# A change to a kernel

A Trainium2 kernel in raw Bass. Each change is traced through the code before it is run; then its result is given, and at the end why.

## The inputs

From the reference program:

~~~python
kernel_name = 'mk_sandwich_d1_jaxref_r4_d31c33'
~~~

The reference program's inputs, by name, type and shape:

~~~text
L0_attn_x: float32 [1, 2048, 1024]
L0_attn_Wq: float32 [1024, 1024]
L0_attn_Wkv: float32 [1024, 512]
L0_attn_Wo: float32 [1024, 1024]
L0_attn_bo: float32 [1024]
L0_ffn_gate_Wq: int32 [2752, 512]
L0_ffn_up_Wq: int32 [2752, 512]
L0_ffn_down_Wq: int32 [1024, 1376]
L0_ffn_gate_scale: float32 [2752, 16]
L0_ffn_gate_zero: float32 [2752, 16]
L0_ffn_up_scale: float32 [2752, 16]
L0_ffn_up_zero: float32 [2752, 16]
L0_ffn_down_scale: float32 [1024, 43]
L0_ffn_down_zero: float32 [1024, 43]
~~~

## The kernel

This version passes the check below. Parts that the changes do not touch are left out, as marked.

~~~python
from contextlib import ExitStack
import concourse.bass as bass
from concourse import mybir
P = 128
BANK = 512
F32, F16, BF16, I32 = mybir.dt.float32, mybir.dt.float16, mybir.dt.bfloat16, mybir.dt.int32
ALU = mybir.AluOpType
ACT = mybir.ActivationFunctionType
AX = mybir.AxisListType
# ... lines 10 to 15 stand in the diff
CS = 64.0
HS = 16.0
MS = QS * QS
MASKED = -1.0e30
LEAST = -3.0e38
def build_constants(nc, ident, identb, causal, ones, sem):
    zeroed, made = sem("consts_zeroed"), sem("consts_made")
    with nc.Block() as block:
# ... lines 24 to 34 left out
                                    pattern=[[-1, P]], channel_multiplier=1).then_inc(made, 1)
class RowNorm:
    def __init__(self, nc, ctx, sem, name, in_scale, out_scale):
        self.nc = nc
        self.keep, self.root_scale = in_scale ** -2, (in_scale / out_scale) ** 2
        sb = lambda n, s: ctx.enter_context(nc.sbuf_tensor(f"{name}_{n}", s, F32))
        self.stats, self.mv = sb("stats", [P, 2, 2, 6]), sb("mv", [P, 2, 2])
        self.var, self.root, self.rstd = sb("var", [P, 2]), sb("root", [P, 2]), sb("rstd", [P, 2])
# ... lines 43 to 49 stand in the diff
            rows = source(s)
            half = rows.shape[-1] // 2
            nc.vector.bn_stats(self.stats[:, s, 0, :], rows[:, 0:half])
            nc.vector.bn_stats(self.stats[:, s, 1, :], rows[:, half:]).then_inc(self.stats_done, 1)
        dve.wait_ge(self.stats_done, 2 * r + 2)
        dve.sem_inc(self.stats_seen, 1)
        for s in range(2):
            nc.vector.bn_aggr(self.mv[:, s, :], self.stats[:, s, :, :]).then_inc(self.aggr_done, 1)
        dve.wait_ge(self.aggr_done, 2 * r + 2)
        nc.vector.tensor_scalar(self.var[:], self.mv[:, :, 1], self.keep, EPS, ALU.mult, ALU.add
                                ).then_inc(self.var_done, 1)
        dve.wait_ge(self.root_done, r + 1)
# ... lines 62 to 69 stand in the diff
                                  ).then_inc(self.root_done, 1)
def project_qk(nc, x, wq, wkv, ident, x_hi, x_lo, w_hi, w_lo, wv_hi, wv_lo, qk_hi, qk_lo, sem):
    T, D = x.shape
    KC = D // P
    QK = qk_hi.shape[0]
    NB, TILES, COLS = T // BANK, BANK // P, QK // P
    VC = wv_hi.shape[2]
    RING = 5
# ... lines 78 to 81 left out
    x_loaded = [sem(f"b_x_loaded{s}") for s in range(TILES)]
    w_loaded = [sem(f"b_w_loaded{s}") for s in range(WBUF)]
    w_cut_hi, w_cut_lo = sem("b_w_cut_hi"), sem("b_w_cut_lo")
    norm_done, turned, x_cut_hi, x_cut_lo = (sem("b_" + n) for n in ("norm_done", "turned", "x_cut_hi", "x_cut_lo"))
    product, hi_done, lo_done = sem("b_product"), sem("b_hi_done"), sem("b_lo_done")
# ... lines 87 to 89 left out
    with ExitStack() as ctx:
        sb = lambda n, s, d=F32: ctx.enter_context(nc.sbuf_tensor("b_" + n, s, d))
        X, XN = sb("x", [P, TILES, D]), sb("xn", [P, TILES, D])
# ... lines 93 to 102 left out
        def of_kind(ap, kind):
            return ap.rearrange("p (g two d) -> p two g d", two=2, g=GROUPS)[:, kind]
        def columns(w, wv, i, kind):
            return (wv[:, i, :] if kind else w[:, i, D:D + VC]).rearrange("p (g d) -> p g d", g=GROUPS)
        def tile(x, b, s):
            return x[:, :, bass.ds((TILES * b + s) * P, P)]
        def all_blocks(eng, body):
            body(0, first=True, last=False)
            with eng.Fori(1, NB - 1) as b:
                body(b, first=False, last=False)
            body(NB - 1, first=False, last=True)
        @block.sync
        def _(sp):
            def load_tile(b, s):
                sp.dma_start(X[:, s, :], x[bass.ds((TILES * b + s) * P, P), :]).then_inc(x_loaded[s], 16)
            def body(b, first, last):
                if not last:
                    for s in range(TILES):
                        sp.wait_ge(norm_done, TILES * b + s + 1)
# ... lines 122 to 142 left out
        def _(pe):
            def turn(b, s):
                pe.wait_ge(norm_done, TILES * b + s + 1)
# ... lines 146 to 150 left out
                for c in range(KC):
                    last = nc.tensor.transpose(turned_rows(b, s)[:, c * P:(c + 1) * P], XN[:, s, c * P:(c + 1) * P], ident[:])
# ... lines 153 to 160 left out
            def body(b, first, last):
                pe.wait_ge(x_cut_lo, TILES * b + TILES)
                if first:
                    for k in range(KC):
                        pe.wait_ge(w_cut_lo, 3 * k + 3)
                        for c in range(RING):
                            done = column_chunk(b, c, k)
                            if k == KC - 1:
                                done.then_inc(product, 1)
                for c in range(COLS):
                    if not (first and c < RING):
                        pe.wait_ge(lo_done, COLS * b + c + 1 - RING)
                        for k in range(KC):
                            done = column_chunk(b, c, k)
                        done.then_inc(product, 1)
# ... lines 176 to 181 left out
        def _(act):
# ... lines 183 to 186 left out
            def body(b, first, last):
                for c in range(COLS):
                    if not (first and c < RING):
                        act.wait_ge(hi_stored[c % RING], 16 * (2 * b + c // RING))
                    act.wait_ge(product, COLS * b + c + 1)
# ... lines 192 to 202 left out
            for i in range(KC):
                act.wait_ge(w_loaded[i % WBUF], 32 * (i // WBUF) + 32)
                nc.scalar.activation(w_hi[:, i, 0:D], W[:, i % WBUF, 0:D], ACT.Copy, scale=WS).then_inc(w_cut_hi, 1)
                for kind in range(2):
                    nc.scalar.activation(columns(w_hi, wv_hi, i, kind), of_kind(W[:, i % WBUF, D:], kind),
# ... lines 208 to 210 left out
        def _(dve):
            def normalise_pair(b, pair):
                at = 2 * pair
                norm.on_vector(dve, 2 * b + pair, lambda s: dve.wait_ge(x_loaded[at + s], 16 * b + 16),
                               lambda s: X[:, at + s, :], lambda s: XN[:, at + s, :], norm_done)
            def cut_tile(b, s):
                dve.wait_ge(x_cut_hi, TILES * b + s + 1)
                nc.vector.tensor_tensor(tile(x_lo, b, s), turned_rows(b, s).rearrange("p (c t) -> p c t", t=P),
                                        tile(x_hi, b, s), ALU.subtract).then_inc(x_cut_lo, 1)
            def body(b, first, last):
                for c in range(COLS):
                    if not (first and c < RING):
                        dve.wait_ge(lo_stored[c % RING], 16 * (2 * b + c // RING))
                    dve.wait_ge(hi_done, COLS * b + c + 1)
                    nc.vector.scalar_tensor_tensor(LO[:, c % RING, :], PS[:, c % RING, :], out_scale,
                                                   HI[:, c % RING, :], ALU.mult, ALU.subtract).then_inc(lo_done, 1)
# ... lines 227 to 235 left out
            for i in range(KC):
                dve.wait_ge(w_cut_hi, 3 * i + 3)
                nc.vector.scalar_tensor_tensor(w_lo[:, i, 0:D], W[:, i % WBUF, 0:D], WS, w_hi[:, i, 0:D],
                                               ALU.mult, ALU.subtract).then_inc(w_cut_lo, 1)
                for kind in range(2):
                    nc.vector.scalar_tensor_tensor(
                        columns(w_lo, wv_lo, i, kind), of_kind(W[:, i % WBUF, D:], kind), WS, columns(w_hi, wv_hi, i, kind),
                        ALU.mult, ALU.subtract).then_inc(w_cut_lo, 1)
            all_blocks(dve, body)
def attend(nc, x_hi, x_lo, wv_hi, wv_lo, qk_hi, qk_lo, v_sb, ident, identb, causal, ones, c_hi, c_lo, sem):
    T = qk_hi.shape[1]
    D = c_hi.shape[1] * P
    HD = D // HEADS
    NT, NB, REP = T // P, T // BANK, HEADS // GROUPS
    TPB = BANK // P
    STACK = 3 * HD
    RING = 5
# ... lines 253 to 264 left out
    STEPS = len(steps)
# ... lines 266 to 288 left out
    for b in range(NB):
        first, last = first_of[b], last_of[b]
# ... lines 291 to 318 left out
    with ExitStack() as ctx:
        sb = lambda n, s, d=F32: ctx.enter_context(nc.sbuf_tensor("c_" + n, s, d))
# ... lines 321 to 332 left out
        def prob(g, s, lo, hi):
            slot = REP * ((STEPS * g + s) % RING)
# ... lines 335 to 381 left out
        def _(pe):
            def visit(g, v):
                buf, parts = g % 2, visits[v]
                diagonal = [(t, u, w, at) for t, u, w, at in parts if u == t // TPB]
                def buffer_free(half):
                    if g or v:
                        pe.wait_ge(maxed, 2 * (VISITS * g + v) - 1 + half)
# ... lines 389 to 394 left out
                for half in range(2):
                    if not diagonal:
                        buffer_free(half)
                    for h in (2 * half, 2 * half + 1):
                        rows = slice(h * HD, (h + 1) * HD)
# ... lines 400 to 444 left out
            def sums_after(g, s):
                for n, (b, a, c, half, place) in enumerate(sums):
# ... lines 447 to 452 left out
                    else:
                        pe.wait_ge(added, 2 * (len(pairs) * g + pairs.index((a, c))) + half + 1)
# ... lines 455 to 472 left out
            halves = [(i, half) for i in range(NT) for half in range(2)]
# ... lines 474 to 549 left out
        def _(dve):
            def visit(g, v):
                for half in range(2):
                    heads = slice(2 * half, 2 * half + 2)
                    dve.wait_ge(unit_done, 2 * (VISITS * g + v) + half + 1)
# ... lines 555 to 558 left out
            def join_maxima(g, b):
# ... lines 560 to 563 left out
                nc.vector.tensor_reduce(NEGMAX[:, :], MAXES[:, g % 2, b, :, :, 0:b + 1]
                                        .rearrange("p h t u -> p (h t) u"),
                                        AX.X, ALU.max, negate=True).then_inc(max_done, 1)
# ... lines 567 to 581 left out
            def invert_piece(g, b, i):
# ... lines 583 to 586 left out
                else:
# ... lines 588 to 592 left out
                    nc.vector.transpose(R[:, :], RT[:].rearrange("p (c o) -> p c o", o=1)
                                        .broadcast_to([P, BANK // HD, HD])).then_inc(spread, 1)
# ... lines 595 to 617 left out
        def _(pool):
            def cut_context(g, b):
# ... lines 620 to 625 left out
                nc.gpsimd.tensor_tensor(CN[:, :], C[:, b % 2, :], R[:], ALU.mult).then_inc(normed, 1)
# ... lines 627 to 629 left out
                nc.gpsimd.tensor_tensor(c_lo[:, g, at], CN[:, :], c_hi[:, g, at], ALU.subtract
                                        ).then_inc(ctx_lo_done, 1)
            def add(g, a, c, lo, hi, shift):
                one, two = prob(g, a, lo, hi), prob(g, c, lo + shift, hi + shift)
                return nc.gpsimd.tensor_tensor(one, one, two, ALU.add)
            def add_pair(g, a, c):
                pool.wait_ge(pv_done, STEPS * g + a + 1)
                pool.wait_ge(exp_done, REP * (STEPS * g + c + 1))
                if len(steps[c][1]) == 1:
                    for half in range(2):
                        add(g, a, c, half * HALF, (half + 1) * HALF, 0).then_inc(added, 1)
# ... lines 641 to 647 left out
            for g in range(GROUPS):
                for a, c in pairs:
                    b = steps[a][0]
                    if a == first_of[b]:
                        for earlier, of in cut_at.get(b, []):
                            if g + earlier >= 0:
                                cut_context(g + earlier, of)
# ... lines 655 to 657 left out
def project_context(nc, c_hi, c_lo, wo, bo, x, x1_dram, ident, x2_hi, x2_lo, sem):
    KC, T = c_hi.shape[1], c_hi.shape[2]
    D = KC * P
# ... lines 661 to 663 left out
    x_loaded, x1_stored = [sem(f"d_x_loaded{s}") for s in range(2)], [sem(f"d_x1_stored{s}") for s in range(2)]
    y_product, y_read, y_normed, x1_done = sem("d_y_product"), sem("d_y_read"), sem("d_y_normed"), sem("d_x1_done")
    norm_done, turned, hi_done, lo_done = sem("d_norm_done"), sem("d_turned"), sem("d_hi_done"), sem("d_lo_done")
    with ExitStack() as ctx:
        sb = lambda n, s, d=F32: ctx.enter_context(nc.sbuf_tensor("d_" + n, s, d))
        WO, BO = sb("wo", [P, 2, D]), sb("bo", [P, D])
        wo_hi, wo_lo = sb("wo_hi", [P, KC, D], F16), sb("wo_lo", [P, KC, D], F16)
        X, Y, X1, XN = (sb(n, [P, 2, D]) for n in ("x", "y", "x1", "xn"))
# ... lines 672 to 675 left out
        raw = [t[:, s, :] for t in (WO, XN, X1, Y) for s in range(2)]
# ... lines 677 to 681 left out
        def _(sp):
            def load_rows(i):
                for s in range(2):
                    sp.dma_start(X[:, s, :], x[tokens(i, s), :]).then_inc(x_loaded[s], 16)
            def store_rows(i):
                for s in range(2):
                    sp.wait_ge(x1_done, 2 * i + s + 1)
                    sp.dma_start(x1_dram[tokens(i, s), :], X1[:, s, :]).then_inc(x1_stored[s], 16)
            for k in range(KC):
                sp.dma_start(raw[k], wo[k * P:(k + 1) * P, :]).then_inc(wo_loaded[k], 16)
            sp.dma_start(BO[:], bo.rearrange("(o n) -> o n", o=1).broadcast_to([P, D])).then_inc(bo_loaded, 16)
# ... lines 693 to 700 left out
        def _(pe):
# ... lines 702 to 708 left out
            def product(i, s):
# ... lines 710 to 713 left out
            def turn(i):
                for s in range(2):
                    pe.wait_ge(norm_done, 2 * i + s + 1)
                    for c in range(KC):
                        last = nc.tensor.transpose(XT[:, s, c * P:(c + 1) * P], XN[:, s, c * P:(c + 1) * P],
# ... lines 719 to 726 left out
            product(1, 0)
            product(1, 1)
            with pe.Fori(2, PAIRS) as i:
                product(i, 0)
                turn(i - 2)
                product(i, 1)
# ... lines 733 to 735 left out
        def _(dve):
            def read_product(i, s):
                dve.wait_ge(y_product, 2 * i + s + 1)
                nc.vector.scalar_tensor_tensor(Y[:, s, :], YP[:, s, :], 1.0 / (CS * WS), BO[:],
                                               ALU.mult, ALU.add).then_inc(y_read, 1)
            def cut_turned(i):
                for s in range(2):
                    dve.wait_ge(hi_done, 2 * i + s + 1)
                    nc.vector.tensor_tensor(x2_lo[:, :, tokens(i, s)], XT[:, s, :].rearrange("p (c t) -> p c t", t=P),
                                            x2_hi[:, :, tokens(i, s)], ALU.subtract).then_inc(lo_done, 1)
            def body(i, first=False, last=False):
                read_product(i, 1)
                y_norm.on_vector(dve, i, lambda s: dve.wait_ge(y_read, 2 * i + s + 1),
                                 lambda s: Y[:, s, :], lambda s: Y[:, s, :], y_normed)
                if not first:
                    cut_turned(i - 1)
                if not last:
# ... lines 753 to 760 stand in the diff
                                               ALU.mult, ALU.subtract).then_inc(wo_cut_lo, 1)
            dve.wait_ge(bo_loaded, 16)
            read_product(0, 0)
            body(0, first=True)
            with dve.Fori(1, PAIRS - 1) as i:
                body(i)
            body(PAIRS - 1, last=True)
# ... lines 768 to 786 left out
        def _(pool):
            def residual(i, first):
                for s in range(2):
                    if not first:
                        pool.wait_ge(x1_stored[s], 16 * i)
                    pool.wait_ge(x_loaded[s], 16 * i + 16)
                    pool.wait_ge(y_normed, 2 * i + s + 1)
                    nc.gpsimd.tensor_tensor(X1[:, s, :], X[:, s, :], Y[:, s, :], ALU.add).then_inc(x1_done, 1)
# ... lines 795 to 797 left out
def gate_and_up(nc, x2_hi, x2_lo, quantised, wd_hi, wd_lo, h_hi, h_lo, sem):
    KC, T = x2_hi.shape[1], x2_hi.shape[2]
    D = KC * P
    NB = T // BANK
    inter = quantised[0][0].shape[1]
    FULL, REST = inter // P, inter % P
    RUN = QGROUP // 2
    JC = D // 2 // P
    assert FULL % 4 == 1 and REST == QGROUP and NB == 4 and D == 2 * BANK and JC == 4
    GATE, UP, DOWN = range(3)
# ... lines 808 to 810 left out
    pairs = [("gate", 0), ("up", 0), ("rest", FULL), ("gate", 2), ("up", 2)]
    pairs += [(kind, c) for c in range(4, FULL - 1, 2) for kind in ("gate", "up")] + [("both", FULL - 1)]
# ... lines 813 to 821 left out
    downs = [(m, half) for m in range(FULL // 2 + 2) for half in range(2)]
# ... lines 823 to 828 left out
    for u in units:
# ... lines 830 to 834 left out
        for place in places:
            number = sum(1 for t in tasks if t[2] == DOWN)
            if number < len(downs):
                down_in.setdefault(u, []).append(number)
                put(u, (None, place, DOWN, number))
    assert sum(1 for t in tasks if t[2] == DOWN) == len(downs)
    unit_of = {k: u for u, ks in beside.items() for k in ks}
    down_task = [k for k, t in enumerate(tasks) if t[2] == DOWN]
# ... lines 843 to 892 left out
    def rows_of_words(task):
        _, _, kind, at = task
        if kind != DOWN or downs[at][0] < FULL // 2:
            return P, 2
        return (P, 1) if downs[at][0] == FULL // 2 else (REST, 1)
    def unpacks(task):
# ... lines 899 to 901 left out
        return [(slice(0, 3 * RUN), 0, False), (slice(3 * RUN, P), 0, True)] if n == P else [(slice(0, REST), 0, True)]
    def down_loads(number):
        m = downs[number][0]
        if m < FULL // 2:
            return [(0, P, m * P)]
        if m == FULL // 2:
            return [(0, 3 * RUN, m * P), (3 * RUN, RUN, m * P)]
# ... lines 909 to 915 stand in the diff
                   (3, 0): [(1, 0), (1, 1)], (3, 1): [(1, 2), (1, 3)]}
    T_MADE = 3 * 2 * JC
    raw_loaded = [sem(f"e_raw_loaded{s}") for s in range(2)]
    unpacked, shifted, scaled, summed = (sem(f"e_{n}") for n in ("unpacked", "shifted", "scaled", "summed"))
    cut_hi, cut_lo = sem("e_cut_hi"), sem("e_cut_lo")
    down_hi, down_lo, down_hi_stored, down_lo_stored = (
        sem(f"e_down_{n}") for n in ("hi", "lo", "hi_stored", "lo_stored"))
    product, copied, joined, silu_done = (sem(f"e_{n}") for n in ("product", "copied", "joined", "silu_done"))
# ... lines 924 to 928 left out
    with ExitStack() as ctx:
        sb = lambda n, s, d=F32: ctx.enter_context(nc.sbuf_tensor("e_" + n, s, d))
# ... lines 931 to 934 left out
        t_hi, t_lo = (sb(n, [P, 2, 3, JC, BANK], F16) for n in ("t_hi", "t_lo"))
# ... lines 936 to 948 left out
        def rows_of(x, p, half, block_of):
            tok = slice((2 * p + block_of) * BANK, (2 * p + block_of + 1) * BANK)
            return x[:, half * JC:(half + 1) * JC, tok]
        def b_of(p, half, block_of):
            return rows_of(x2_hi, p, half, block_of), rows_of(x2_lo, p, half, block_of)
# ... lines 954 to 959 left out
        def t_no(p, i, j):
            return 3 * (JC * p + j) + i if i < 4 else T_MADE + JC * p + j + 1
        def t_made_no(p, i, j):
            return 2 * (JC * p + j) + i if i < 3 else 2 * 2 * JC + JC * p + j + 1
        def height(q):
            return REST if role(q) == "rest" else P
# ... lines 966 to 972 left out
        def tile_of(u, name):
            if not fast(u[0]):
                return bank(u, name), product, product_no[u + (name,)]
            return summed_in(u, name), joined, join_no[u + (name,)]
        @block.sync
        def _(sp):
            def load(k):
                slot = k % 2
                if k >= 2:
                    sp.wait_ge(scaled, k - 1)
                _, _, kind, at = tasks[k]
                if kind == DOWN:
                    words, scales, zeros = quantised[DOWN]
                    half = downs[at][1]
                    cols = slice(half * BANK, (half + 1) * BANK)
                    for first, n, row in down_loads(at):
                        g = row // RUN
# ... lines 990 to 997 stand in the diff
                    sp.dma_start(RAW[:, slot, :].rearrange("p (j i) -> p j i", j=JC),
# ... lines 999 to 1006 stand in the diff
                        into = slice(of * REST, (of + 1) * REST)
# ... lines 1008 to 1019 stand in the diff
                c = 2 * m if planes == 2 else FULL - 1 + m - FULL // 2
                cols = slice(half * BANK, (half + 1) * BANK)
                for buf, done, dram, stored in ((DH, down_hi, wd_hi, down_hi_stored), (DL, down_lo, wd_lo, down_lo_stored)):
                    sp.wait_ge(done, number + 1)
                    sp.dma_start(dram[c * P:c * P + n * planes, cols].rearrange("(c p) d -> p c d", c=planes),
                                 buf[0:n, 0:planes, :]).then_inc(stored, 16)
            for k in range(AT_START + 2):
                load(k)
            for u in units:
                for k in beside.get(u, []):
                    if k + 2 < len(tasks):
                        load(k + 2)
# ... lines 1032 to 1034 left out
                for name in hs(q):
                    i = h_no[u + (name,)] - 1
                    c, half = output(q, name)
                    n = height(q)
                    at = slice((2 * p + half) * BANK, (2 * p + half + 1) * BANK)
# ... lines 1040 to 1049 left out
        def _(pe):
# ... lines 1051 to 1057 left out
            def quarter(u, name, slot, rows, first, last):
                out, (xh, xl), s = bank(u, name), rows, u[0] % 2
                for j in range(JC):
                    wh, wl = (w[:, s, slot, j * P:(j + 1) * P] for w in (w_hi, w_lo))
                    nc.tensor.matmul(out, wh, xh[:, j, :], start=(first and j == 0), stop=False)
                    nc.tensor.matmul(out, wh, xl[:, j, :], start=False, stop=False)
                    done = nc.tensor.matmul(out, wl, xh[:, j, :], start=False, stop=(last and j == JC - 1))
                return done
            def plain(u):
                q, p = u
                for name in products(q):
                    bank_free(u, name)
                    row, col = (0, int(name) - 1) if len(name) == 1 else (int(name[0]) - 1, int(name[1]) - 1)
                    if row:
                        pe.wait_ge(cut_lo, cut_no[q, "W2"])
                    quarter(u, name, (A11, S3)[row], b_of(p, 0, col), True, False)
                    quarter(u, name, (A12, A22)[row], b_of(p, 1, col), False, True).then_inc(product, 1)
            def strassen(u):
# ... lines 1076 to 1079 left out
                for name, weights, slot, rows in steps:
# ... lines 1081 to 1083 left out
                    if q == PLAIN and name == "P6":
                        pe.wait_ge(t_cut_lo, t_no(p, 3, JC - 1))
                    if q == PLAIN and name == "P4":
                        pe.wait_ge(t_cut_lo, t_no(p, 4, JC - 1))
                    quarter(u, name, slot, rows, True, True).then_inc(product, 1)
# ... lines 1089 to 1092 left out
        def _(dve):
            def unpack(k):
                slot, (q, i, kind, at) = k % 2, tasks[k]
# ... lines 1096 to 1098 left out
                dve.wait_ge(raw_loaded[slot], loaded_by(k))
                for part, plane, odd in unpacks(tasks[k]):
                    if odd:
                        last = nc.vector.tensor_scalar(NIBBLES[part, plane, :], RAW[part, slot, :], 15, None,
                                                       ALU.bitwise_and)
                    else:
                        last = nc.vector.tensor_scalar(NIBBLES[part, plane, :], RAW[part, slot, :], 4, 15,
# ... lines 1106 to 1109 left out
                earlier = [t[3] for t in tasks[:k] if t[2] == DOWN and t[1] == i]
# ... lines 1111 to 1113 left out
                nc.vector.tensor_tensor(W[0:n, i, 0:planes, :], NIBBLES[0:n, 0:planes, :],
                                        ZEROS[0:n, slot, :].unsqueeze(1).broadcast_to([n, planes, BANK]),
                                        ALU.subtract).then_inc(shifted, 1)
            def cut_down(number):
# ... lines 1118 to 1122 left out
                nc.vector.scalar_tensor_tensor(DL[0:n, 0:planes, :], W[0:n, i, 0:planes, :], WS, DH[0:n, 0:planes, :],
                                               ALU.mult, ALU.subtract).then_inc(down_lo, 1)
            def cut(q, name):
                dve.wait_ge(cut_hi, cut_no[q, name])
                (lo, of), (hi, _) = cut_of(name, q, w_lo), cut_of(name, q, w_hi)
                nc.vector.scalar_tensor_tensor(lo, of, GS, hi, ALU.mult, ALU.subtract).then_inc(cut_lo, 1)
            def make_t1_t2(p, j):
# ... lines 1130 to 1132 left out
                parts = 3 * (JC * p + j)
                if parts:
                    dve.wait_ge(t_cut_lo, t_no(p, 2, j) - 3)
                nc.vector.tensor_tensor(t1, b12, b11, ALU.subtract).then_inc(t_part, 1)
                nc.vector.tensor_tensor(t2, l12, l11, ALU.subtract).then_inc(t_part, 1)
# ... lines 1138 to 1140 left out
                nc.vector.tensor_tensor(t2, b22, t1, ALU.subtract).then_inc(t_part, 1)
                dve.wait_ge(t_part, parts + 3)
                nc.vector.tensor_tensor(t2, t2, l22, ALU.add).then_inc(t_made, 1)
            def make_t4(p, j):
                (b21, l21), (c2, d2) = ((hi[:, j, :], lo[:, j, :]) for hi, lo in (b_of(p, 1, 0), t_of(p, 2)))
                t4, other = t_sum(p, 4, j), S[:, 1, :] if p else P1
                parts = 3 * 2 * JC + 2 * (JC * p + j)
                dve.wait_ge(t_cut_lo, t_no(p, 4, j) - 2 if j >= 2 else t_no(0, 4, JC - 1) if p else T_MADE)
                if p:
                    dve.wait_ge(cut_lo, cut_no[PLAIN, "S"])
                if JC * p + j:
                    dve.wait_ge(t_made, t_made_no(p, 4, j) - 1)
                nc.vector.tensor_tensor(t4, b21, c2, ALU.subtract).then_inc(t_part, 1)
                nc.vector.tensor_tensor(other, l21, d2, ALU.subtract).then_inc(t_part, 1)
                dve.wait_ge(t_part, parts + 2)
                nc.vector.tensor_tensor(t4, t4, other, ALU.add).then_inc(t_made, 1)
            def cut_t(p, i, j):
                hi, lo = t_of(p, i)
                dve.wait_ge(t_cut_hi, t_no(p, i, j))
                nc.vector.tensor_tensor(lo[:, j, :], t_sum(p, i, j), hi[:, j, :], ALU.subtract).then_inc(t_cut_lo, 1)
            def gated(u, name):
# ... lines 1162 to 1165 left out
                of, signal, value = tile_of(u, name)
# ... lines 1167 to 1171 left out
                up = of[n:2 * n, :] if role(q) == "rest" else of
                nc.vector.scalar_tensor_tensor(H[0:n, i % 2, :], up, HS * in_scale, SILU[0:n, p, silu_slot(gate_name), :],
                                               ALU.mult, ALU.mult).then_inc(h_done, 1)
            def join(u, name):
                q, p = u
                no = join_no[u + (name,)]
                of, with_, out = {"U2": ("P6", P1, U2), "U3": ("P7", U2, U3), "22": ("P5", U3, None),
# ... lines 1179 to 1185 left out
                if name in ("U2", "U3") and u == (PLAIN, 0):
                    dve.wait_ge(t_cut_lo, t_no(0, 4, JC - 1))
# ... lines 1188 to 1193 left out
                dve.wait_ge(product, product_no[u + (of,)])
                nc.vector.tensor_tensor(out, bank(u, of), with_, ALU.add).then_inc(joined, 1)
# ... lines 1196 to 1270 left out
        def _(act):
            def cut(q, name):
                hi, of = cut_of(name, q, w_hi)
# ... lines 1274 to 1279 left out
                nc.scalar.activation(hi, of, ACT.Copy, scale=GS).then_inc(cut_hi, 1)
# ... lines 1281 to 1289 left out
            def cut_t(p, i, j):
                hi, _ = t_of(p, i)
                if i == 3:
                    act.wait_ge(t3_made, JC * p + j + 1)
                else:
                    act.wait_ge(t_made, t_made_no(p, i, j))
                if i == 4:
                    act.wait_ge(product, product_no[PLAIN - 1, p, "22"])
                nc.scalar.activation(hi[:, j, :], t_sum(p, i, j), ACT.Copy).then_inc(t_cut_hi, 1)
            def silu(u, name):
# ... lines 1300 to 1302 left out
                of, signal, value = tile_of(u, name)
# ... lines 1304 to 1307 left out
                nc.scalar.activation(SILU[0:n, p, silu_slot(name), :], of[0:n, :], ACT.Silu, scale=in_scale
# ... lines 1309 to 1319 left out
            def plain(u):
                q, p = u
                names = products(q)
                if u in made_beside:
                    for n, (of, j) in enumerate(made_beside[u]):
                        cut_t(of, 1, j)
                        cut_t(of, 2, j)
                        silu(u, names[n])
                        lead(u, names[n])
                        cut_t(of, 3, j)
# ... lines 1330 to 1348 left out
            def strassen(u):
# ... lines 1350 to 1352 left out
                act.wait_ge(t_cut_lo, t_no(0, 4, JC - 1))
                act.wait_ge(product, product_no[u + ("P1",)])
# ... lines 1355 to 1387 left out
        def _(pool):
            def scale(k):
# ... lines 1390 to 1392 left out
                nc.gpsimd.tensor_tensor(w, w, SCALES[0:n, k % 2, :].unsqueeze(1).broadcast_to([n, planes, BANK]), ALU.mult
                                        ).then_inc(scaled, 1)
            def sums(q):
                a11, a12, a21, a22 = W[:, 0, 0, :], W[:, 0, 1, :], W[:, 1, 0, :], W[:, 1, 1, :]
                done = sums_before(q)
# ... lines 1398 to 1400 left out
                if q == PLAIN + 1:
                    pool.wait_ge(t_cut_lo, t_no(1, 4, JC - 1))
# ... lines 1403 to 1405 left out
                pool.wait_ge(summed, done + 1)
                nc.gpsimd.tensor_tensor(S[:, 1, :], S[:, 0, :], a11, ALU.subtract).then_inc(summed, 1)
                pool.wait_ge(summed, done + 2)
                nc.gpsimd.tensor_tensor(S[:, 2, :], a12, S[:, 1, :], ALU.subtract).then_inc(summed, 1)
                nc.gpsimd.tensor_tensor(a21, a11, a21, ALU.subtract).then_inc(summed, 1)
            def make_t3(p, j):
                (b12, l12), (b22, l22) = ((hi[:, j, :], lo[:, j, :]) for hi, lo in (b_of(p, 0, 1), b_of(p, 1, 1)))
                t3, other, no = t_sum(p, 3, j), P1, JC * p + j
# ... lines 1414 to 1416 left out
                nc.gpsimd.tensor_tensor(t3, b22, b12, ALU.subtract).then_inc(t3_part, 1)
                nc.gpsimd.tensor_tensor(other, l22, l12, ALU.subtract).then_inc(t3_part, 1)
                pool.wait_ge(t3_part, 2 * no + 2)
                nc.gpsimd.tensor_tensor(t3, t3, other, ALU.add).then_inc(t3_made, 1)
            def trail(u, name):
# ... lines 1422 to 1426 left out
                nc.gpsimd.tensor_tensor(HL[0:n, i % 2, :], H[0:n, i % 2, :], HH[0:n, i % 2, :], ALU.subtract
# ... lines 1428 to 1430 left out
            for u in units:
# ... lines 1432 to 1436 left out
                for of, j in made_beside.get(u, []):
                    make_t3(of, j)
                for name in hs(q):
                    trail(u, name)
def project_down(nc, h_hi, h_lo, w_hi, w_lo, x1_dram, out, sem):
    D = w_hi.shape[1]
    inter, T = h_hi.shape
    FULL, REST = inter // P, inter % P
    CHUNKS = FULL + 1
# ... lines 1446 to 1448 left out
    parts = [(0, 1), (1, 3), (3, 6), (6, 10), (10, APART), (APART, FULL)]
    w_loaded, part_loaded = ([sem(f"f_{n}_loaded{i}") for i in range(len(parts))] for n in ("w", "part"))
    h_loaded = [sem(f"f_h_loaded{u}") for u in range(2)]
    x_loaded = [sem(f"f_x_loaded{u}") for u in range(2)]
    stored = [sem(f"f_stored{u}") for u in range(2)]
    product, normed, added, cleared = sem("f_product"), sem("f_normed"), sem("f_added"), sem("f_cleared")
    with ExitStack() as ctx:
        sb = lambda n, s, d=F32: ctx.enter_context(nc.sbuf_tensor("f_" + n, s, d))
        wd_hi, wd_lo = (sb(n, [P, CHUNKS, D], F16) for n in ("wd_hi", "wd_lo"))
        H_HI, H_LO = (sb(n, [P, 2, CHUNKS, BLOCK], F16) for n in ("h_hi", "h_lo"))
        X = sb("x", [P, 2, 2, D])
        Z = sb("z", [P, 2, 2, D])
        norm = RowNorm(nc, ctx, sem, "f_norm", HS * WS, 1.0)
        YP = ctx.enter_context(nc.psum_tensor("f_yp", [P, 2, 2, D], F32))
        block = ctx.enter_context(nc.Block())
        def rows(i, u):
# ... lines 1465 to 1475 stand in the diff
                sp.wait_ge(added, 4 * i + 2 * u + 2)
                sp.dma_start(out[rows(i, u), :].rearrange("(s p) d -> p s d", p=P), Z[:, u]).then_inc(stored[u], 16)
            for i, (first, end) in enumerate(parts):
                for u in range(2):
                    for buf, src in ((H_HI, h_hi), (H_LO, h_lo)):
                        sp.dma_start(buf[:, u, first:end, :], src[first * P:end * P, rows(0, u)]
                                     .rearrange("(c p) t -> p c t", p=P)).then_inc(part_loaded[i], 16)
                        if end == FULL:
# ... lines 1484 to 1495 stand in the diff
                sp.wait_ge(stored[u], 16 * ROUNDS)
        @block.tensor
        def _(pe):
            def part_product(u, s, c):
                hh, hl = (h[:, u, c, s * P:(s + 1) * P] for h in (H_HI, H_LO))
                for stat, w, a, z in ((hh, wd_hi, 1, 0), (hh, wd_lo, 0, 0), (hl, wd_hi, 0, 1)):
                    for n in range(0, D, BANK):
# ... lines 1503 to 1505 left out
            def arrived(c):
                for i, (first, end) in enumerate(parts):
                    if c == first:
                        pe.wait_ge(w_loaded[i], 16 * (4 if end == FULL else 2))
                        pe.wait_ge(part_loaded[i], 16 * (8 if end == FULL else 4))
            def first_round():
# ... lines 1512 to 1518 left out
                for u in range(2):
                    for s in range(2):
                        for c in range(APART, CHUNKS):
                            last = part_product(u, s, c)
                        last.then_inc(product, 1)
            first_round()
            with pe.Fori(1, ROUNDS) as i:
                for u in range(2):
                    pe.wait_ge(h_loaded[u], 64 * i)
                    for s in range(2):
# ... lines 1529 to 1531 left out
                        last.then_inc(product, 1)
        @block.vector
        def _(dve):
            def normalise(i, u, first):
                if not first:
                    dve.wait_ge(stored[u], 16 * i)
                norm.on_vector(dve, 2 * i + u, lambda s: dve.wait_ge(product, 4 * i + 2 * u + s + 1),
# ... lines 1539 to 1545 left out
        def _(act):
            for i, (first, end) in enumerate(parts):
                for buf, src in ((wd_hi, w_hi), (wd_lo, w_lo)):
                    act.dma_start(buf[:, first:end, :], src[first * P:end * P, :].rearrange("(c p) d -> p c d", p=P)
                                  ).then_inc(w_loaded[i], 16)
                    if end == FULL:
                        act.dma_start(buf[0:REST, FULL, :], src[FULL * P:, :]).then_inc(w_loaded[i], 16)
# ... lines 1553 to 1555 left out
        def _(pool):
            for h in (H_HI, H_LO):
                nc.gpsimd.memset(h[REST:P, :, FULL, :], 0.0)
            for w in (wd_hi, wd_lo):
                last = nc.gpsimd.memset(w[REST:P, FULL, :], 0.0)
            last.then_inc(cleared, 1)
            pool.wait_ge(cleared, 1)
            with pool.Fori(0, ROUNDS) as i:
                for u in range(2):
                    pool.wait_ge(x_loaded[u], 16 * i + 16)
                    for s in range(2):
                        pool.wait_ge(normed, 4 * i + 2 * u + s + 1)
                        nc.gpsimd.tensor_tensor(Z[:, u, s, :], X[:, u, s, :], Z[:, u, s, :], ALU.add
                                                ).then_inc(added, 1)
def sandwich_layer(nc, x, wq, wkv, wo, bo, gate_q, up_q, down_q, gate_s, gate_z, up_s, up_z,
                   down_s, down_z, out):
    T, D = x.shape
    NT, KC = T // P, D // P
    VC = wkv.shape[1] // 2
    QK = D + VC
    inter = gate_q.shape[1]
    qk_hi, qk_lo = (nc.dram_tensor(n, (QK, T), F16).ap() for n in ("qk_hi", "qk_lo"))
    h_hi, h_lo = (nc.dram_tensor(n, (inter, T), F16).ap() for n in ("h_hi", "h_lo"))
    wd_hi, wd_lo = (nc.dram_tensor(n, (inter, D), F16).ap() for n in ("wd_hi", "wd_lo"))
    x1_dram = nc.dram_tensor("x1_dram", (T, D), F32).ap()
    with ExitStack() as whole:
        def sem(name):
            return whole.enter_context(nc.semaphore(name))
        def tensor(stack, name, shape, dtype, side="left"):
            return stack.enter_context(nc.sbuf_tensor(name, shape, dtype, side=side))
# ... lines 1586 to 1588 left out
        with ExitStack() as context:
# ... lines 1590 to 1597 left out
            ffn = whole.enter_context(ExitStack())
            x2_hi, x2_lo = (tensor(ffn, n, [P, KC, T], F16, "right") for n in ("x2_hi", "x2_lo"))
            project_context(nc, c_hi, c_lo, wo, bo, x, x1_dram, ident, x2_hi, x2_lo, sem)
        gate_and_up(nc, x2_hi, x2_lo, ((gate_q, gate_s, gate_z), (up_q, up_s, up_z), (down_q, down_s, down_z)),
                    wd_hi, wd_lo, h_hi, h_lo, sem)
        ffn.close()
        project_down(nc, h_hi, h_lo, wd_hi, wd_lo, x1_dram, out, sem)
# ... lines 1605 to 1616 stand in the diff
    from concourse.bass_utils import run_bass_kernel_spmd
    nc = bacc.Bacc("TRN2", target_bir_lowering=False, num_devices=1)
    arrays, args = {}, []
    shape = np.shape(inputs["L0_attn_x"])
    for name in INPUTS:
        a = np.asarray(inputs[name])
        if name == "L0_attn_x":
# ... lines 1624 to 1629 stand in the diff
                a = np.concatenate(by_run(a), axis=1)
        a = np.ascontiguousarray(a)
        arrays[name] = a
        args.append(nc.dram_tensor(name, a.shape, mybir.dt.from_np(a.dtype), kind="ExternalInput").ap())
    args.append(nc.dram_tensor("out", shape[1:], F32, kind="ExternalOutput").ap())
    sandwich_layer(nc, *args)
    result = run_bass_kernel_spmd(nc, [arrays], core_ids=[0])
    return result.results[0]["out"].reshape(shape)
~~~

## The check

Each version is built for the chip and then run in the instruction-level simulator with its race detector on. The run must end, and the outputs must be finite and agree with the reference within bounds. A version can fail by a data race, a semaphore race, a deadlock, NaN or inf, wrong values, a read of memory that it has not written, or a refusal by the build. The simulator fills memory that was never written with NaN and refuses most reads of bytes that still belong to an earlier tile.

## Change 1, to the kernel above

~~~diff
--- before.py
+++ after.py
@@ -10,6 +10,7 @@
 EPS = 1e-5
 HEADS, GROUPS = 32, 8
 QGROUP = 64
+RUNS = 4
 XS = 16.0
 WS = 1024.0
 QS = 16.0
@@ -43,7 +44,7 @@
         self.stats_done, self.stats_seen, self.aggr_done, self.var_done, self.root_done, self.rstd_done = (
             sem(f"{name}_{n}") for n in
             ("stats_done", "stats_seen", "aggr_done", "var_done", "root_done", "rstd_done"))
-    def on_vector(self, dve, r, wait_source, source, target, done, arranged=lambda ap: ap):
+    def on_vector(self, dve, r, wait_source, source, target, done, halves=None):
         nc = self.nc
         for s in range(2):
             wait_source(s)
@@ -62,8 +63,11 @@
         nc.vector.reciprocal(self.rstd[:], self.root[:]).then_inc(self.rstd_done, 1)
         dve.wait_ge(self.rstd_done, r + 1)
         for s in range(2):
-            nc.vector.tensor_scalar(target(s), arranged(source(s)), self.mv[:, s, 0:1], self.rstd[:, s:s + 1],
-                                    ALU.subtract, ALU.mult).then_inc(done, 1)
+            for to, of in ([(target(s), source(s))] if halves is None else
+                           [(target(s)[:, half], halves(source(s))[:, half]) for half in range(2)]):
+                last = nc.vector.tensor_scalar(to, of, self.mv[:, s, 0:1], self.rstd[:, s:s + 1],
+                                               ALU.subtract, ALU.mult)
+            last.then_inc(done, 1)
     def on_scalar(self, act, r):
         act.wait_ge(self.var_done, r + 1)
         self.nc.scalar.activation(self.root[:], self.var[:], ACT.Sqrt, scale=self.root_scale
@@ -753,8 +757,9 @@
                     dve.wait_ge(x1_done, 2 * i + 1)
                     read_product(i + 1, 0)
                 x_norm.on_vector(dve, i, lambda s: dve.wait_ge(x1_done, 2 * i + s + 1), lambda s: X1[:, s, :],
-                                 lambda s: XN[:, s, :].rearrange("p (two j q) -> p j q two", two=2, q=P), norm_done,
-                                 lambda ap: ap.rearrange("p (j q two) -> p j q two", two=2, q=P))
+                                 lambda s: XN[:, s, :].rearrange("p (two j q r) -> p two j q r", two=2, r=RUNS, q=P // RUNS),
+                                 norm_done,
+                                 lambda ap: ap.rearrange("p (j r q two) -> p two j q r", two=2, r=RUNS, q=P // RUNS))
             for k in range(KC):
                 dve.wait_ge(wo_cut_hi, k + 1)
                 nc.vector.scalar_tensor_tensor(wo_lo[:, k, :], raw[k], WS, wo_hi[:, k, :],
@@ -909,7 +914,7 @@
         return [(0, REST, FULL // 2 * P + RUN)]
     def copies(task):
         _, _, kind, at = task
-        return 3 * len(down_loads(at)) if kind == DOWN else 3 if kind is not None else 2 * (1 + 2 * P // RUN)
+        return 3 * len(down_loads(at)) if kind == DOWN else 3 if kind is not None else 2 * (1 + 2 * JC)
     def loaded_by(k):
         return 16 * sum(copies(tasks[i]) for i in range(k % 2, k + 1, 2))
     made_beside = {(0, 0): [(0, 0)], (0, 1): [(0, 1)], (1, 0): [(0, 2)], (1, 1): [(0, 3)], (2, 0): [], (2, 1): [],
@@ -990,8 +995,10 @@
                         sp.dma_start(RAW[first:first + n, slot, :], words[row:row + n, cols]
                                      ).then_inc(raw_loaded[slot], 16)
                         for table, dst in ((zeros, ZEROS), (scales, SCALES)):
+                            runs = table[g:g + n // RUN, cols]
                             sp.dma_start(dst[first:first + n, slot, :],
-                                         table[g:g + n // RUN, cols].unsqueeze(1).broadcast_to([n // RUN, RUN, BANK])
+                                         runs.unsqueeze(0).broadcast_to([RUN, P // RUN, BANK]) if row + P <= FULL // 2 * P
+                                         else runs.unsqueeze(1).broadcast_to([n // RUN, RUN, BANK])
                                          ).then_inc(raw_loaded[slot], 16)
                 elif kind is not None:
                     words, scales, zeros = quantised[kind]
@@ -999,8 +1006,8 @@
                                  words.rearrange("(j p) i -> p j i", p=P)[:, :, at * P:(at + 1) * P]
                                  ).then_inc(raw_loaded[slot], 16)
                     for table, dst in ((zeros, ZEROS), (scales, SCALES)):
-                        sp.dma_start(dst[:, slot, :], table[:, at * BANK:(at + 1) * BANK].unsqueeze(1)
-                                     .broadcast_to([P // RUN, RUN, BANK])).then_inc(raw_loaded[slot], 16)
+                        sp.dma_start(dst[:, slot, :], table[:, at * BANK:(at + 1) * BANK].unsqueeze(0)
+                                     .broadcast_to([RUN, P // RUN, BANK])).then_inc(raw_loaded[slot], 16)
                 else:
                     for of in (GATE, UP):
                         words, scales, zeros = quantised[of]
@@ -1008,12 +1015,12 @@
                         sp.dma_start(RAW[:, slot, :].rearrange("p (j i) -> p j i", j=JC)[:, :, into],
                                      words.rearrange("(j p) i -> p j i", p=P)[:, :, at * P:]
                                      ).then_inc(raw_loaded[slot], 16)
-                        for r in range(P // RUN):
+                        for j in range(JC):
+                            col = at * BANK + j * REST
                             for table, dst in ((zeros, ZEROS), (scales, SCALES)):
-                                sp.dma_start(dst[r * RUN:(r + 1) * RUN, slot, :]
-                                             .rearrange("p (j i) -> p j i", j=JC)[:, :, into],
-                                             table[r:r + 1, at * BANK:].rearrange("r (j i) -> r j i", j=JC)
-                                             .broadcast_to([RUN, JC, REST])).then_inc(raw_loaded[slot], 16)
+                                sp.dma_start(dst[:, slot, j * P + into.start:j * P + into.stop],
+                                             table[:, col:col + REST].unsqueeze(0).broadcast_to([RUN, P // RUN, REST])
+                                             ).then_inc(raw_loaded[slot], 16)
             def store_down(number):
                 m, half = downs[number]
                 n, planes = rows_of_words(tasks[down_task[number]])
@@ -1465,11 +1472,12 @@
             return bass.ds((2 * i + u) * BLOCK, BLOCK)
         @block.sync
         def _(sp):
-            def load(i, u):
+            def load_h(i, u):
                 for buf, src in ((H_HI, h_hi), (H_LO, h_lo)):
                     sp.dma_start(buf[:, u, 0:FULL, :], src[0:FULL * P, rows(i, u)].rearrange("(c p) t -> p c t", p=P)
                                  ).then_inc(h_loaded[u], 16)
                     sp.dma_start(buf[0:REST, u, FULL, :], src[FULL * P:, rows(i, u)]).then_inc(h_loaded[u], 16)
+            def load_x(i, u):
                 sp.dma_start(X[:, u], x1_dram[rows(i, u), :].rearrange("(s p) d -> p s d", p=P)
                              ).then_inc(x_loaded[u], 16)
             def store(i, u):
@@ -1484,12 +1492,13 @@
                             sp.dma_start(buf[0:REST, u, FULL, :], src[FULL * P:, rows(0, u)]
                                          ).then_inc(part_loaded[i], 16)
             for u in range(2):
-                sp.dma_start(X[:, u], x1_dram[rows(0, u), :].rearrange("(s p) d -> p s d", p=P)
-                             ).then_inc(x_loaded[u], 16)
+                load_x(0, u)
             with sp.Fori(0, ROUNDS - 1) as i:
                 for u in range(2):
+                    sp.wait_ge(product, 4 * i + 2 * u + 2)
+                    load_h(i + 1, u)
                     store(i, u)
-                    load(i + 1, u)
+                    load_x(i + 1, u)
             for u in range(2):
                 store(ROUNDS - 1, u)
             for u in range(2):
@@ -1605,12 +1614,17 @@
 INPUTS = ["L0_attn_x", "L0_attn_Wq", "L0_attn_Wkv", "L0_attn_Wo", "L0_attn_bo", "L0_ffn_gate_Wq", "L0_ffn_up_Wq",
           "L0_ffn_down_Wq", "L0_ffn_gate_scale", "L0_ffn_gate_zero", "L0_ffn_up_scale", "L0_ffn_up_zero",
           "L0_ffn_down_scale", "L0_ffn_down_zero"]
+def by_turns(rows):
+    full = rows // P * P
+    return [at + r * (P // RUNS) + q for at in range(0, full, P) for q in range(P // RUNS) for r in range(RUNS)] + list(
+        range(full, rows))
 def even_then_odd(rows):
-    return [i for at in range(0, rows, 2 * P) for odd in range(2) for i in range(at + odd, min(at + 2 * P, rows), 2)]
+    words = by_turns(rows // 2)
+    return [2 * w + odd for at in range(0, rows // 2, P) for odd in range(2) for w in words[at:at + P]]
 def by_run(table):
     inter = table.shape[1]
-    runs = table.reshape(4, 4, inter)
-    return [runs[:, :, at:at + P].transpose(1, 0, 2).reshape(4, -1) for at in range(0, inter, P)]
+    runs = table.reshape(-1, RUNS, inter)
+    return [runs[:, :, at:at + P].transpose(1, 0, 2).reshape(RUNS, -1) for at in range(0, inter, P)]
 def kernel(**inputs):
     import numpy as np
     from concourse import bacc
@@ -1624,6 +1638,8 @@
             a = a.reshape(shape[1:])
         if name.startswith("L0_ffn"):
             a = a.T
+        if name.startswith("L0_ffn") and name.endswith("Wq"):
+            a = a[by_turns(a.shape[0])]
         if name.startswith(("L0_ffn_gate", "L0_ffn_up")):
             a = a[:, even_then_odd(a.shape[1])]
             if not name.endswith("Wq"):
~~~

### Trace

1. The hunks in order.
 - `RUNS = 4` is a new constant.
 - `RowNorm.on_vector` takes `halves`. The normalising `tensor_scalar` becomes one instruction or two per `s`, with one increment of `done`.
 - The `x_norm` call permutes columns from `X1` into `XN`.
 - `copies` for the combined rest task uses `2 * JC`.
 - DOWN, gate/up and rest loads of `ZEROS`/`SCALES` use a different broadcast.
 - `project_down` on SP splits `load` into `load_h` and `load_x`, and adds a wait on `product`.
 - On the host, `by_turns`, `even_then_odd`, `by_run` and a row permutation of the three `Wq` arrays change.

2. Counts in `on_vector`. With `halves=None` the list has one pair, as before. With halves, two instructions run and `last.then_inc(done, 1)` fires once per `s`, so `norm_done` still reaches 2i+s+1. Does the increment cover the first half? The Trainium skill's PSUM page states that the VectorE queue is strict FIFO and that engine-attached updates fire on completion. The second instruction therefore signals after the first. Both read the `rstd` that `wait_ge(self.rstd_done, r + 1)` protects.

3. Shapes in `x_norm`. D = 1024. The target `p (two j q r)` with two=2, q=32, r=4 gives j=4. `[:, half]` is [128,4,32,4] with steps 128, 4, 1. The source `p (j r q two)` gives [128,4,32,4] with steps 256, 2, 64. Shapes match, and three free dims were already used before. Both tensors are fp32 in SBUF. The halves together write columns 0–511 and 512–1023, so all of `XN` is covered before `norm_done`.

4. Could the first half overwrite `XN` while PE still transposes round i-1? `cut_turned(i - 1)` precedes it on the same queue and waits `hi_done` at 2(i-1)+s+1. It then reads `XT`, the result of those transposes. Splitting the write leaves this order in front of both halves. `X1` is overwritten by Pool only after `y_normed` of round i+1, which DVE issues behind both halves of round i.

5. Contraction order of gate and up. `XN` column two·512+128j+4q+r holds x1 column 256j+64r+2q+two. That is word 128j+32r+q, nibble `two`. On the host, `by_turns(512)` puts word at+32r+q at position at+4q+r. Position 4q+r of chunk j is then the same word. Sample: j=1, r=2, q=3 gives x column 256+128+6=390, word 195 = 128+64+3, position 128+14, as `XN` has it.

6. Their scales. Word 128j+32r+q belongs to run 4j+r, because RUN=32. The partition is p=4q+r, so the run is p mod 4. `table[...].unsqueeze(0).broadcast_to([RUN, P // RUN, BANK])` yields (q,r) to row r, and flattened this lands on partition 4q+r. `by_run` with 16 rows reshapes to (4,4,inter), so row r, column 128j+i holds run 4j+r. The zero step and row step are on the DRAM side. The destination is the same plain 128-partition slice, whose flattening against a three-dim source was already needed by the earlier [4,32,512] form.

7. The rest columns. The last block of the table has 4·64 columns starting at `FULL * BANK`, since each full block gave 4·128=512. `col = at * BANK + j * REST` selects [4,64] for j. The destination is `j * P + of * REST` to plus 64, the same place as `(j i)[:, :, into]`. For j=3, UP, it is 448–511. Over j and `of` all 512 columns and all 128 partitions are written. DMAs number 2·(1+4·2)=18, and `copies` gives 2·(1+8)=18, so `loaded_by` agrees exactly.

8. DOWN. Rows of words are inter/2 = 64·FULL+32 = (FULL//2)·128+96. `by_turns` permutes the first (FULL//2)·128 and leaves 96 in order. For m < FULL//2, row+128 is at most (FULL//2)·128, so the interleaved broadcast with n=128 and four table rows is taken. At m=FULL//2, row+128 exceeds the bound, so the old form is used with n=96 (three rows) or 32 (one). The rest load of 64 rows from +32 also takes it, with two rows. Does any tail take the wrong branch? None does: the smallest tail row is already the bound itself.

9. Intermediate order. `even_then_odd` emits 2·words even and then odd in blocks of 128 words. Chunk 2m, row 4q+r, is intermediate 2(128m+32r+q). `store_down` writes plane 0 of the word at partition 4q+r to that same `wd` row. In the tail, 96 evens then 96 odds fill chunk FULL-1 with 96 evens and 32 odds, and the rest with 64 odds. This matches `down_loads`. Gate and up weights, scales and zeros all receive the same column permutation. Output columns D of the down weights and `x1_dram` stay unpermuted, as the residual needs.

10. SP in `project_down`. May `load_h(i+1,u)` overwrite H too early? PE's `product` increments run u0s0, u0s1, u1s0, u1s1, so 4i+2u+2 means both s of buffer u are finished. At i=0: 2 for u=0 and 4 for u=1. At i=1: 6 and 8. At ROUNDS-2: 4·ROUNDS-6 and 4·ROUNDS-4. In the first round the earlier chunks of both buffers are issued before the last loop, and the skill's TensorE page states that matmuls complete in program order. The setup loads of H are ordered through `part_loaded` and PE. Pool's memsets touch partitions REST to P of chunk FULL, while `load_h` writes only 0:REST there.

11. Semaphores. `load_h` gives 4·16=64 per u and round; PE waits `h_loaded[u]` at 64i. `load_h(i+1,u)` starts only after PE has passed 64i, so no later increment can satisfy an earlier wait. `x_loaded` still rises by 16 after `added` at 4i+2u+2, which also protects the old X. For u=1 the same holds on its own pair of semaphores.

12. Could the new wait close a cycle? `product` of (i,u) needs H of round i, loaded one trip earlier, and the YP buffer u read by normalisation (i-1,u). That needs `stored[u]` at 16(i-1), from store(i-2,u), already issued. Nothing needed lies behind the wait on SP. PE's own wait lines are left out, but they predate the change and cannot name a later store than DVE requires. Round 0 needs no store.

13. The permutations agree on both sides of each product, and counts agree. The riskiest new access is `load_h(i + 1, u)` over H while DVE and Pool still work on round i. It is closed by `sp.wait_ge(product, 4 * i + 2 * u + 2)`, since only PE reads H. The forecast is a pass; the remaining doubt is how the builder treats a leading zero-step dim.

Verdict before the run: it passes the check (chance of passing: 91 in 100).

### Result

The version passed the check.

## Why change 1 passed

A near version was refused by the build:

~~~text
AssertionError: Cannot rearrange SBTensorHandle or PSumTensorHandle across different partitions
  line 1604, in sandwich_layer: gate_and_up(nc, x2_hi, x2_lo, ((gate_q, gate_s, gate_z), (up_q, up_s, up_z), (down_q, down_s, down_z)),
  line 977, in gate_and_up: @block.sync
  line 1028, in _: load(k)
  line 1002, in load: sp.dma_start(dst[:, slot, :].rearrange("(r q) i -> q r i", q=RUN),
~~~

From that version to this one (the hunks that bear on the fault; 3 others are left out):

~~~diff
--- before.py
+++ after.py
@@ -754,6 +758,7 @@
                     read_product(i + 1, 0)
                 x_norm.on_vector(dve, i, lambda s: dve.wait_ge(x1_done, 2 * i + s + 1), lambda s: X1[:, s, :],
-                                 lambda s: XN[:, s, :].rearrange("p (two j q) -> p j q two", two=2, q=P), norm_done,
-                                 lambda ap: ap.rearrange("p (j q two) -> p j q two", two=2, q=P))
+                                 lambda s: XN[:, s, :].rearrange("p (two j q r) -> p two j q r", two=2, r=RUNS, q=P // RUNS),
+                                 norm_done,
+                                 lambda ap: ap.rearrange("p (j r q two) -> p two j q r", two=2, r=RUNS, q=P // RUNS))
             for k in range(KC):
                 dve.wait_ge(wo_cut_hi, k + 1)
@@ -910,5 +915,5 @@
     def copies(task):
         _, _, kind, at = task
-        return 3 * len(down_loads(at)) if kind == DOWN else 3 if kind is not None else 2 * (1 + 2 * P // RUN)
+        return 3 * len(down_loads(at)) if kind == DOWN else 3 if kind is not None else 2 * (1 + 2 * JC)
     def loaded_by(k):
         return 16 * sum(copies(tasks[i]) for i in range(k % 2, k + 1, 2))
@@ -991,6 +996,8 @@
                                      ).then_inc(raw_loaded[slot], 16)
                         for table, dst in ((zeros, ZEROS), (scales, SCALES)):
-                            sp.dma_start(dst[first:first + n, slot, :].rearrange("(r q) i -> q r i", q=RUN),
-                                         table[g:g + n // RUN, cols].unsqueeze(0).broadcast_to([RUN, n // RUN, BANK])
+                            runs = table[g:g + n // RUN, cols]
+                            sp.dma_start(dst[first:first + n, slot, :],
+                                         runs.unsqueeze(0).broadcast_to([RUN, P // RUN, BANK]) if row + P <= FULL // 2 * P
+                                         else runs.unsqueeze(1).broadcast_to([n // RUN, RUN, BANK])
                                          ).then_inc(raw_loaded[slot], 16)
                 elif kind is not None:
@@ -1000,6 +1007,5 @@
                                  ).then_inc(raw_loaded[slot], 16)
                     for table, dst in ((zeros, ZEROS), (scales, SCALES)):
-                        sp.dma_start(dst[:, slot, :].rearrange("(r q) i -> q r i", q=RUN),
-                                     table[:, at * BANK:(at + 1) * BANK].unsqueeze(0)
+                        sp.dma_start(dst[:, slot, :], table[:, at * BANK:(at + 1) * BANK].unsqueeze(0)
                                      .broadcast_to([RUN, P // RUN, BANK])).then_inc(raw_loaded[slot], 16)
                 else:
@@ -1010,10 +1016,10 @@
                                      words.rearrange("(j p) i -> p j i", p=P)[:, :, at * P:]
                                      ).then_inc(raw_loaded[slot], 16)
-                        for r in range(P // RUN):
+                        for j in range(JC):
+                            col = at * BANK + j * REST
                             for table, dst in ((zeros, ZEROS), (scales, SCALES)):
-                                sp.dma_start(dst[r * RUN:(r + 1) * RUN, slot, :]
-                                             .rearrange("p (j i) -> p j i", j=JC)[:, :, into],
-                                             table[r:r + 1, at * BANK:].rearrange("r (j i) -> r j i", j=JC)
-                                             .broadcast_to([RUN, JC, REST])).then_inc(raw_loaded[slot], 16)
+                                sp.dma_start(dst[:, slot, j * P + into.start:j * P + into.stop],
+                                             table[:, col:col + REST].unsqueeze(0).broadcast_to([RUN, P // RUN, REST])
+                                             ).then_inc(raw_loaded[slot], 16)
             def store_down(number):
                 m, half = downs[number]
@@ -1609,10 +1615,15 @@
           "L0_ffn_down_Wq", "L0_ffn_gate_scale", "L0_ffn_gate_zero", "L0_ffn_up_scale", "L0_ffn_up_zero",
           "L0_ffn_down_scale", "L0_ffn_down_zero"]
+def by_turns(rows):
+    full = rows // P * P
+    return [at + r * (P // RUNS) + q for at in range(0, full, P) for q in range(P // RUNS) for r in range(RUNS)] + list(
+        range(full, rows))
 def even_then_odd(rows):
-    return [i for at in range(0, rows, 2 * P) for odd in range(2) for i in range(at + odd, min(at + 2 * P, rows), 2)]
+    words = by_turns(rows // 2)
+    return [2 * w + odd for at in range(0, rows // 2, P) for odd in range(2) for w in words[at:at + P]]
 def by_run(table):
     inter = table.shape[1]
-    runs = table.reshape(4, 4, inter)
-    return [runs[:, :, at:at + P].transpose(1, 0, 2).reshape(4, -1) for at in range(0, inter, P)]
+    runs = table.reshape(-1, RUNS, inter)
+    return [runs[:, :, at:at + P].transpose(1, 0, 2).reshape(RUNS, -1) for at in range(0, inter, P)]
 def kernel(**inputs):
     import numpy as np
@@ -1628,4 +1639,6 @@
         if name.startswith("L0_ffn"):
             a = a.T
+        if name.startswith("L0_ffn") and name.endswith("Wq"):
+            a = a[by_turns(a.shape[0])]
         if name.startswith(("L0_ffn_gate", "L0_ffn_up")):
             a = a[:, even_then_odd(a.shape[1])]
~~~

The place where this could most easily have broken is the scale and zero-point load. Word rows are now interleaved, so partition 4q+r needs table row r. The near version kept the partitions in run order on the SBUF side, with `dst[:, slot, :].rearrange("(r q) i -> q r i", q=RUN)`. The build stopped there: "Cannot rearrange SBTensorHandle or PSumTensorHandle across different partitions". The Trainium skill's SBUF page agrees that a compute operand's partitions come from dim 0 alone, and its DMA page warns that later SBUF-side dims stay inside one partition's row; the rule that decides the refusal is the message's.

This version leaves `dst[:, slot, :]` plain and moves the reordering to DRAM: `table[:, at * BANK:(at + 1) * BANK].unsqueeze(0)` broadcast to [32, 4, 512]. Flattened, index (q, r) is partition 4q+r and receives row r. The words must then come in the same order. `a = a[by_turns(a.shape[0])]` puts word 32r+q of each block at 4q+r, and the `XN` target `p two j q r` puts the activation there too. The unpermuted DOWN tail keeps `runs.unsqueeze(1)`. For the rest columns, 2·(1+2·4)=18 copies match `2 * (1 + 2 * JC)`.

The trace in hindsight. The forecast was right. Step 6 decided it: broadcast on the DRAM side, plain destination slice. Steps 5, 8 and 9 carry the same order through words, tail and intermediate rows; recounted, x column 390 is word 195 and lands at 128+14. Step 10's values 2, 4, 6, 8 and 4·ROUNDS-6, 4·ROUNDS-4 hold. Step 12 rested on PE wait lines that are left out, and step 10's first-round order partly on them; step 4 rested on the unprinted ACT lines that signal `hi_done`. The pass settles, for build and simulator, step 13's doubt about the leading zero-step dim and the race question over H; on the chip both are not run.

To carry over. When a change interleaves rows over partitions, check that no DMA rearranges its SBUF destination across different partitions (here the scale and zero-point loads do the reordering on the DRAM side with a plain SBUF destination), and that words, scales and activations agree on the index formula, in any unpermuted tail too.
